# A change to a kernel

A Trainium2 kernel in Tile. Each change is traced through the code before it is run; then its result is given, and at the end why.

## The inputs

The reference program's inputs, by name, type and shape:

~~~text
x: float32 [6250, 256]
src: int32 [200000]
dst: int32 [200000]
edge_attr_3: float32 [200000, 3]
L0_gnn_W: float32 [256, 256]
L0_gnn_a_src: float32 [8, 32]
L0_gnn_a_dst: float32 [8, 32]
L0_gnn_edge_W: float32 [256, 3]
L0_gnn_edge_b: float32 [256]
L0_gnn_bias: float32 [256]
L0_mix_Wq: float32 [256, 256]
L0_mix_bq: float32 [256]
L0_mix_Wk: float32 [256, 256]
L0_mix_bk: float32 [256]
L0_mix_Wv: float32 [256, 256]
L0_mix_bv: float32 [256]
L0_mix_Wo: float32 [256, 256]
L0_mix_bo: float32 [256]
L0_mix_W1: float32 [256, 1024]
L0_mix_b1: float32 [1024]
L0_mix_W2: float32 [1024, 256]
L0_mix_b2: float32 [256]
L0_mix_ln1_g: float32 [256]
L0_mix_ln1_b: float32 [256]
L0_mix_ln2_g: float32 [256]
L0_mix_ln2_b: float32 [256]
L0_ffn_W1: float32 [256, 1024]
L0_ffn_b1: float32 [1024]
L0_ffn_Wg: float32 [1024, 8]
L0_ffn_bg: float32 [8]
L0_ffn_Wd: float32 [8, 1024, 256]
L0_ffn_bd: float32 [8, 256]
~~~

## The kernel

This version passes the check below. Parts that the changes do not touch are left out, as marked.

~~~python
import numpy as np
import concourse.bass as bass
import concourse.tile as tile
from concourse import mybir
from concourse.bass import ds
F32 = mybir.dt.float32
FR = mybir.dt.float32r
F16 = mybir.dt.float16
BF = mybir.dt.bfloat16
I32 = mybir.dt.int32
AF = mybir.ActivationFunctionType
ALU = mybir.AluOpType
AX = mybir.AxisListType
ET = mybir.EngineType
N = 6250
D = 256
# ... lines 17 to 19 left out
NG = 98
NGP = 104
NCP = NGP * 16
ROWC = 13
NSUB = 2 * NG
# ... lines 25 to 28 left out
WG = tuple(int(np.ceil(11.1 * (g + 1) / NG)) + 2 for g in range(NG))
WMAX = max(WG)
WIN = 113
AOFF = WIN - 1
ADUM = 6400
AROWS = ADUM + 256
COMB = ((74, 98), (50, 74), (23, 50), (10, 23), (0, 10))
NB = len(COMB)
PAIRS = tuple(((0,) if p == 24 else (47 - 2 * p, 48 - 2 * p)) for p in range(25))
# ... lines 38 to 44 stand in the diff
XROW = 1282
HID = 1024
NEXP = 8
def rows_of(v):
    return np.ascontiguousarray(np.repeat(v.reshape((4, 4) + v.shape[1:]).swapaxes(0, 1).reshape(v.shape), 8, axis=0))
def host_consts():
# ... lines 51 to 61 left out
    c["side"] = np.concatenate([cp[None, :] < k, cp[None, :] > k], 1).astype(np.float32)
# ... lines 63 to 78 left out
    for k, v in c.items():
        off[k] = (n, n + v.shape[1])
        n += v.shape[1]
        cols.append(v)
    return off, np.ascontiguousarray(np.concatenate(cols, 1).astype(np.float32))
COFF, CONSTS = host_consts()
def host_layout(i):
# ... lines 86 to 104 left out
    for t in range(ROWC):
# ... lines 106 to 112 left out
        rec.append(r.reshape(128, 448))
# ... lines 114 to 125 left out
    cg = [g0 for g0, _ in COMB if g0 > 0]
    a["bound"] = np.array([[first[16 * k] for k in cg] + [last[16 * k + 7] for k in cg] + [first[16 * k] for k in MBG[:-1]]], it)
    fj, lj = first[::8], slast
    ent = np.zeros((64, NB, 4), it)
# ... lines 130 to 136 left out
    a["ent"] = ent.reshape(64, NB * 4)
    a["entR"] = np.ascontiguousarray(ent[:, :, 0].T.reshape(1, NB * 64))
# ... lines 139 to 164 left out
    a["fbg"] = g("L0_ffn_bg").reshape(1, 8)
    a["fWd"] = np.ascontiguousarray(g("L0_ffn_Wd").reshape(8, 8, 128, D).transpose(0, 2, 1, 3).reshape(NEXP * 128, 8 * D))
    a["fbd"] = g("L0_ffn_bd")
    a["tokid"] = np.arange(NP, dtype=np.float32).reshape(NT, 128).T.copy()
    a["srcR"] = np.ascontiguousarray(srcp.reshape(NCP, 128))
    a["dstE"] = np.ascontiguousarray(ch)
# ... lines 171 to 183 stand in the diff
    def step(self, j):
        while True:
            if j["want"] is None:
                r = next(j["job"], None)
                if r is None:
                    j["dead"] = True
                    return False
                j["want"] = r
# ... lines 192 to 209 stand in the diff
                self.new.append(j["held"].pop(i))
            elif k == "take":
                i = next(i for i, h in enumerate(self.new) if h[0] == r[1])
                j.setdefault("held", []).append(self.new.pop(i))
            elif k == "ev":
                ks = r[1] if isinstance(r[1], list) else [r[1]]
                if any(e not in self.events for e in ks):
                    return False
                at = max(self.events[e] for e in ks)
                j["top"], j["base"] = max(j["top"], at), max(j["base"], at)
            elif k == "set":
                self.events[r[1]] = j["top"] + (r[2] if len(r) > 2 else 0)
                self.moved = True
            elif k == "spawn":
                self.spawn(r[1], r[2], j["top"])
# ... lines 225 to 228 left out
    def run(self):
        while self.jobs:
# ... lines 231 to 237 left out
            best = None
            for j in self.jobs:
# ... lines 240 to 242 left out
                ready = j["base"] if len(r) > 2 and r[2] == "i" else j["top"]
                cost = self.switch if len(r) > 3 and r[3] != self.table else 0
                key = (max(ready, self.free.get(r[0], 0)) + 3 * cost, j["rank"])
                if best is None or key < best[0]:
                    best = (key, j, ready, cost)
            if best is None:
                assert not self.jobs, ("stuck", [(j["rank"], j["want"]) for j in self.jobs])
                return
            (start, _), j, ready, cost = best
# ... lines 252 to 257 left out
            if self.log is not None:
                self.log.append((r[0], start, end, j["rank"], j["job"].__name__))
            self.used[r[0]] = self.used.get(r[0], 0) + r[1]
            j["base"] = ready
            j["top"] = max(j["top"], end + self.LAT[r[0]])
# ... lines 263 to 265 left out
class K:
    def __init__(self, ctx, nc, tc, A, out):
        self.ctx, self.nc, self.tc, self.A, self.out = ctx, nc, tc, A, out
        ec = ctx.enter_context
        self.cst = ec(tc.tile_pool(name="cst", bufs=1))
        self.ps = ec(tc.tile_pool(name="ps", bufs=1, space=bass.MemoryType.PSUM))
        self.dr = ec(tc.tile_pool(name="dr", bufs=1, space=bass.MemoryType.DRAM))
        self.plan = Plan(dict(zh=2, aT=2, nu=1, sm=1, d=2, tl=3))
    def c(self, name):
# ... lines 275 to 280 stand in the diff
        self.nc.scalar.activation(hi, src, AF.Copy)
        yield "V", 70 + 1.05 * n
        self.nc.vector.tensor_tensor(lo, src, hi.bitcast(F32) if hi.dtype == FR else hi, op=ALU.subtract)
    def rstd(self, wk, out, var, n, name):
        nc = self.nc
# ... lines 286 to 300 left out
    def first(self, wk):
        nc, A, cst, dr = self.nc, self.A, self.cst, self.dr
        V, S = nc.vector, nc.scalar
        S.preload_act_table_set("natural_log_exp_and_others")
        self.cs = cst.tile([128, CONSTS.shape[1]], F32, name="cs")
        self.ones = cst.tile([128, 128], F32, name="ones")
        V.memset(self.ones, 1.0)
        self.rs = cst.tile([128, NT], F32, name="rs")
        self.nmr = cst.tile([128, NT], F32, name="nmr")
        self.tab = dr.tile([TPAD, TROW], F32, name="tab")
        self.xt = dr.tile([NT, 128, 512], F32, name="xt")
        self.acc = dr.tile([AROWS, 264], F32, name="acc")
        self.fp = dr.tile([NSUB, 264], F32, name="fp")
        self.at = dr.tile([NGP, 36, 512], F32, name="at")
        self.grec = dr.tile([128, NGP, 56], I32, name="grec")
        self.reld = dr.tile([NCP * 128], F16, name="reld")
        self.mrow = dr.tile([NCP, 386], BF, name="mrow")
        self.mrefd = dr.tile([128, NG + 1, 2], F32, name="mrefd")
        self.base = dr.tile([NP, D], F32, name="base")
        self.iow = cst.tile([128, WMAX, 2], F16, name="iow")
        self.rel2 = cst.tile([128, NSUB], F32, name="rel2")
        self.mref = cst.tile([128, NG + 1, 2], F32, name="mref")
        self.flag = cst.tile([1, 1], I32, name="flag")
        self.est = cst.tile([128, 4, D], FR, name="estk")
        self.ad = cst.tile([128, 2], F32, name="ad")
# ... lines 326 to 332 stand in the diff
        V, S, PE = nc.vector, nc.scalar, nc.tensor
        W = wk.tile([128, 2, D], F32, name="Wn", bufs=1)
        WT = wk.tile([128, 2, D], F32, name="WTn", bufs=1)
        acol = wk.tile([128, 2, 2], F32, name="acol", bufs=1)
        yield "D", 600
# ... lines 338 to 345 left out
        V.scalar_tensor_tensor(sq, Wf, 1.0, Wf, op0=ALU.mult, op1=ALU.mult, accum_out=ss[:, 0:1])
# ... lines 347 to 350 left out
        yield ("get", "sm")
        yield "T", 200
        p = self.bank("sm")
        PE.matmul(p[:, 0:2], self.ones, ss, start=True, stop=True)
        t = wk.tile([128, 4], F32, name="p2t", bufs=1)
        b = wk.tile([128, 1], I32, name="p2b", bufs=1)
# ... lines 357 to 362 left out
        yield ("put", "sm")
# ... lines 364 to 370 left out
        V.tensor_single_scalar(b, t[:, 3:4].bitcast(I32), 0x7F800000, op=ALU.bitwise_and)
# ... lines 372 to 374 left out
        for m in range(2):
            yield ("get", "sm")
            pw = self.bank("sm")
# ... lines 378 to 383 left out
            yield ("put", "sm")
        self.weh = wk.tile([128, 2, 264], FR, name="weh", bufs=1)
        self.wel = wk.tile([128, 2, 264], FR, name="wel", bufs=1)
        yield from self.split(we, self.weh, self.wel, 528)
        yield ("set", "we")
    def p_stats(self, wk):
        nc, V = self.nc, self.nc.vector
# ... lines 391 to 398 left out
    def p_batch(self, wk, b, x):
        V = self.nc.vector
        yield ("ev", ("x", b))
        st = wk.tile([128, 7, 2], F32, name="st", bufs=3)
        bs = wk.tile([128, 7, 6], F32, name="bs", bufs=3)
# ... lines 404 to 409 left out
        sl = slice(7 * b, 7 * b + 7)
# ... lines 411 to 414 left out
            yield ("spawn", self.p_tile(wk, 7 * b + k, x[:, k, :]), 7 * b + k)
    def p_tile(self, wk, t, x):
        nc = self.nc
        V, S, PE = nc.vector, nc.scalar, nc.tensor
# ... lines 419 to 421 left out
        S.activation(xn, x, AF.Identity, bias=self.nmr[:, t:t + 1], scale=self.rs[:, t:t + 1])
# ... lines 423 to 452 left out
        V, S = nc.vector, nc.scalar
# ... lines 454 to 464 left out
        V.tensor_tensor(est, est, esa, op=ALU.add)
# ... lines 466 to 473 left out
    def p_index(self, wk):
        nc, A = self.nc, self.A
        V, S, P = nc.vector, nc.scalar, nc.gpsimd
# ... lines 477 to 498 left out
        V.tensor_tensor(self.rel2, sbr, cfs, op=ALU.subtract)
        V.tensor_tensor(self.rel2, self.rel2, pms, op=ALU.subtract)
        on2 = self.ones[0:96, 0:1].to_broadcast([96, 256])
        V.tensor_scalar(self.on2, on2, 1.0, None, op0=ALU.mult)
# ... lines 503 to 528 left out
    def p_block(self, wk, t):
        nc, A = self.nc, self.A
        V, S, P = nc.vector, nc.scalar, nc.gpsimd
# ... lines 532 to 549 left out
        V.tensor_tensor(rq, di, dc(3), op=ALU.subtract)
# ... lines 551 to 560 left out
        V.tensor_tensor(eq, eq, self.c("side").rearrange("p (n c) -> p n c", n=2)[:, :, None, :].to_broadcast([128, 2, 8, 16]), op=ALU.mult)
# ... lines 562 to 578 left out
        ne = wk.tile([128, 128], F32, name="n_jk", bufs=1)
# ... lines 580 to 607 left out
    def prologue(self, mx):
        self.dc = mx.tile([128, 6 * ROWC], I32, name="dc", bufs=1)
        self.bad = self.cst.tile([128, 20], F32, name="bad")
        with self.tc.tile_pool(name="su", bufs=2, side="right") as wk:
            self.first(wk)
            self.nc.scalar.dma_start(self.dc, self.A["dcols"])
            pl = self.plan
            pl.spawn(self.p_weights(wk), -1)
            pl.spawn(self.p_stats(wk), -2)
            pl.spawn(self.p_encoder(wk), 101)
            pl.spawn(self.p_index(wk), 102)
            pl.spawn(self.p_blocks(mx, (12, 11)), 100)
            pl.run()
    def edge_pools(self, wk):
        self.wk = wk
        self.ld, self.gt, self.st, self.oh, self.gi = {}, {}, {}, {}, {}
        self.npair = 0
        self.at4 = [self.wk.tile([128, 512], FR, name=f"at4{k}", bufs=1) for k in range(2)]
        z = self.wk.tile([128, 264], F32, name="z", bufs=1)
        self.nc.vector.memset(z, 0.0)
        self.nc.scalar.dma_start(self.acc.rearrange("(p a) f -> p a f", p=128), z[:, None, :].to_broadcast([128, AROWS // 128, 264]))
        for t in self.at4:
            self.nc.vector.tensor_scalar(t, z[:, 0:1].to_broadcast([128, 512]), self.c("one2"), None, op0=ALU.add)
    def e_loads(self):
        nc, wk = self.nc, self.wk
        t3 = self.tab.bitcast(F16).rearrange("n (s f) -> s n f", s=2)[:, :, 0:256]
        for i in range(NG):
# ... lines 635 to 649 left out
            for q in range(4):
                yield "D", 950
                v = nc.values_load(gi[0:1, 48 + q:49 + q], engines=[ET.SP], min_val=0, max_val=N,
                                   skip_runtime_bounds_check_because="destinations and the padding lie in 0..N")
# ... lines 654 to 668 left out
        nc, wk = self.nc, self.wk
# ... lines 670 to 702 left out
    def e_pair(self, i, q, j, n):
        nc, wk = self.nc, self.wk
        V, S, PE = nc.vector, nc.scalar, nc.tensor
        at4, rb, mk, hw, _ = self.ld[i]
# ... lines 707 to 715 left out
        at = self.st[i]
# ... lines 717 to 737 left out
    def e_softmax(self, i, prs):
        nc, wk = self.nc, self.wk
        g = NG - 1 - i
        V, S, PE = nc.vector, nc.scalar, nc.tensor
# ... lines 742 to 744 left out
        W = WG[g]
# ... lines 746 to 759 left out
        at = self.st.pop(i)
# ... lines 761 to 767 left out
        aT = wk.tile([128, 128], F32, name="a3")
        yield "V", 202
        V.scalar_tensor_tensor(aT, a1, 0.2, a1, op0=ALU.mult, op1=ALU.max)
        th = wk.tile([128, 2], F32, name="th")
        jk = wk.tile([128, 256], F32, name="jk", bufs=1)
# ... lines 773 to 795 left out
        V.tensor_tensor(d, aT, m, op=ALU.subtract)
# ... lines 797 to 800 left out
        S.activation(ex, d, AF.Exp, scale=self.invs)
        yield ("get", "sm")
        xp = self.bank("sm")
# ... lines 804 to 814 left out
        sl = wk.tile([128, 16, W, 8], F16, name="sl", bufs=1)
# ... lines 816 to 823 left out
    def e_aggregate(self, i, s, msk, eh, el, sh, sl):
        nc, wk = self.nc, self.wk
        V, S, PE = nc.vector, nc.scalar, nc.tensor
# ... lines 827 to 830 left out
        W = WG[g]
# ... lines 832 to 849 left out
        for h in range(2):
            yield ("get", "nu")
            nu = self.ps.tile([128, 8, W, 4], F32, name="nu", bufs=1)
# ... lines 853 to 883 left out
        v = nc.values_load(self.ld[i][4][0:1, 52 + s:53 + s], engines=[ET.Activation], min_val=0, max_val=N,
                           skip_runtime_bounds_check_because="destinations and the padding lie in 0..N")
# ... lines 886 to 888 left out
    def edges(self):
        pl = self.plan
# ... lines 891 to 894 left out
    def c_batch(self, wk, b):
        nc, A = self.nc, self.A
        V, S, PE, P = nc.vector, nc.scalar, nc.tensor, nc.gpsimd
# ... lines 898 to 939 left out
        P.indirect_dma_start(out=FR_[:nb], out_offset=None, in_=self.acc, in_offset=bass.IndirectOffsetOnAxis(ap=ix[:nb, 0:1], axis=0))
# ... lines 941 to 970 left out
        for k, R in enumerate((TR, FR_)):
            yield "V", 450
            V.tensor_tensor(R[:nb, 0:256].rearrange("p (h e) -> p h e", h=8), R[:nb, 0:256].rearrange("p (h e) -> p h e", h=8), rt[:nb, k, :, None].to_broadcast([nb, 8, 32]), op=ALU.mult)
            V.tensor_tensor(R[:nb, 256:264], R[:nb, 256:264], rt[:nb, k, :], op=ALU.mult)
        yield "V", 350
        V.tensor_tensor(TR[:nb], TR[:nb], FR_[:nb], op=ALU.add)
        yield ("get", "d")
# ... lines 978 to 984 left out
        yield "P", 1040
        P.indirect_dma_start(out=self.acc, out_offset=bass.IndirectOffsetOnAxis(ap=ix[:nb, 1:2], axis=0), in_=ro[:nb], in_offset=None)
        yield ("set", ("cb", b), 2500)
    def m_weight(self, wk, src, hi, lo, n):
        stg = wk.tile([128, 2048], F32, name="big", bufs=1)
        yield "D", 600
        self.nc.sync.dma_start(stg[:, 0:n], src)
        yield ("set", ("mw", id(hi)), 3000)
        yield ("ev", ("mw", id(hi)))
        st = stg[:, 0:n]
        yield "S", 90 + 0.9 * n
        self.nc.scalar.activation(hi, st, AF.Copy)
        yield "V", 70 + 1.05 * n
        self.nc.vector.tensor_tensor(lo, st, hi.bitcast(F32), op=ALU.subtract)
    def m_prep(self, wk):
        nc, A, V, S, PE, P = self.nc, self.A, self.nc.vector, self.nc.scalar, self.nc.tensor, self.nc.gpsimd
        yield ("ev", "blocks")
        self.wb = wk.tile([128, 2, 2048], FR, name="m_wb", bufs=1)
        self.wkv = [self.wb[:, s, 0:1024].rearrange("p (j f) -> p j f", j=2) for s in range(2)]
        for k, n in enumerate(("Wk", "Wv")):
            w = [self.wkv[s][:, :, 256 * k:256 * k + 256] for s in range(2)]
            yield from self.m_weight(wk, A[n], w[0], w[1], 512)
        br = wk.tile([128, 2048], F32, name="big", bufs=1)[0:96, 0:512]
        self.brow = wk.tile([96, 512], FR, name="m_brow", bufs=1)
# ... lines 1009 to 1012 left out
        yield "V", 300
        V.tensor_tensor(br[64:96, 0:256], br[64:96, 0:256], br[64:96, 256:512], op=ALU.add)
        yield "S", 500
        S.activation(self.brow, br, AF.Copy)
        yield "V", 1700
# ... lines 1018 to 1024 stand in the diff
        V.memset(self.kvacc, 0.0)
        for k in range(2):
            V.memset(self.vt[k], 1.0)
        yield ("spawn", self.x_weights(wk), 1070)
        for t in range(NT):
            if t >= 2:
                yield ("ev", ("a", t - 2))
            yield ("spawn", self.m_a(wk, t), 1000 + t)
        yield ("ev", [("a", NT - 1), ("a", NT - 2), "wd"])
# ... lines 1034 to 1039 left out
        wqo = wk.tile([128, 2, 2, 2, 256], FR, name="m_wqo", bufs=1)
# ... lines 1041 to 1044 left out
        yield from self.m_weight(wk, A["Wq"], f(wq[:, 0]), f(wq[:, 1]), 512)
        yield from self.m_weight(wk, A["Wo"], f(wo[:, 0]), f(wo[:, 1]), 512)
# ... lines 1047 to 1050 left out
        stg = wk.tile([128, 2048], F32, name="big", bufs=1)
        yield "D", 3000
        nc.sync.dma_start(stg, A["W1"])
# ... lines 1054 to 1062 left out
        for j in range(2):
            sj = stg[:, 1024 * j:1024 * j + 1024]
# ... lines 1065 to 1068 left out
        yield ("get", "d")
        d = self.bank("d")
        yield "T", 3500
        for m in range(8):
            for j in range(2):
                PE.matmul(d[:, m:m + 1], stg[:, 1024 * j + 128 * m:1024 * j + 128 * m + 128], lnc[:, 2 + j:3 + j], start=(j == 0), stop=(j == 1))
# ... lines 1075 to 1078 left out
        yield ("spawn", self.m_loads(wk), 1099)
        for p in range(25):
            if p >= 1:
                yield ("ev", ("b1", p - 1))
            yield ("spawn", self.m_b(wk, p), 1100 + p)
        yield ("ev", [("b", p) for p in range(25)])
        yield ("set", "mixed")
    def m_a(self, wk, t):
        nc = self.nc
        V, S, PE = nc.vector, nc.scalar, nc.tensor
# ... lines 1089 to 1106 left out
        S.activation(r, r, AF.Exp, scale=-1.0)
# ... lines 1108 to 1125 left out
    def norm(self, wk, y, sm, nt, name):
        V, S = self.nc.vector, self.nc.scalar
        jk = self.jk
# ... lines 1129 to 1139 left out
        S.activation(a(2), a(2), AF.Exp, scale=-0.5)
        yield "V", 80
        V.tensor_tensor(a(3), a(2), a(2), op=ALU.mult)
# ... lines 1143 to 1145 left out
        V.scalar_tensor_tensor(a(4), a(3), 1.5, a(2), op0=ALU.add, op1=ALU.mult)
        yield "V", 80
        V.tensor_tensor(a(5), a(4), a(0), op=ALU.mult)
# ... lines 1149 to 1164 left out
    def m_b(self, wk, p):
        nc = self.nc
        V, S, PE, P = nc.vector, nc.scalar, nc.tensor, nc.gpsimd
        nt, t0 = len(PAIRS[p]), PAIRS[p][0]
# ... lines 1169 to 1193 left out
        sm = wk.tile([128, 2], F32, name="m_sm", bufs=4)
        for t in range(nt):
# ... lines 1196 to 1206 left out
            at = wk.tile([128, 256], F32, name="m_at", bufs=1)
# ... lines 1208 to 1215 left out
            aT = wk.tile([128, 2, 2, 128], FR, name="m_aT", bufs=1)
# ... lines 1217 to 1243 left out
        xT = wk.tile([128, 2, 2, 256], FR, name="m_xT", bufs=1)
# ... lines 1245 to 1249 left out
        x1 = wk.tile([128, 2, 256], F32, name="m_x1", bufs=1)
# ... lines 1251 to 1269 left out
        sm = wk.tile([128, 2], F32, name="m_sm", bufs=4)
# ... lines 1271 to 1294 left out
    def pow2(self, wk, s, sq, name):
        nc, V, S = self.nc, self.nc.vector, self.nc.scalar
# ... lines 1297 to 1303 left out
        S.activation(t, t, AF.Exp, scale=0.5)
        yield "V", 300
        V.tensor_single_scalar(b, t.bitcast(I32), 0x7F800000, op=ALU.bitwise_and)
# ... lines 1307 to 1309 left out
    def x_weights(self, wk):
        nc, A = self.nc, self.A
        V, S, PE = nc.vector, nc.scalar, nc.tensor
# ... lines 1313 to 1316 left out
        for e in range(9):
            stg = wk.tile([128, 2048], F32, name="m_w2", bufs=1)
            jk = wk.tile([128, 2048], F32, name="m_wqo", bufs=1)
            yield "D", 600, "i"
            nc.sync.dma_start(stg, A["fWd"][128 * e:128 * e + 128] if e < 8 else A["fW1"])
            yield ("set", ("xw", e), 4000)
            yield ("ev", ("xw", e))
            for j in range(2):
                yield "S", 1050, "i"
                S.activation(jk[:, 0:1024], stg[:, 1024 * j:1024 * j + 1024], AF.Square, accum_out=sq[:, 2 * e + j:2 * e + j + 1], scale=1.0 if e < 8 else 32.0)
        yield "V", 100
        V.scalar_tensor_tensor(b[:, 8:16], b[:, 0:8], 2.0, b[:, 0:8], op0=ALU.mult, op1=ALU.mult, accum_out=sq[:, 18:19])
        yield ("get", "d")
# ... lines 1330 to 1337 left out
        wi = yield from self.pow2(wk, self.sw, t[:, 0:1], "x_pw")
        hi = yield from self.pow2(wk, self.sh, t[:, 1:2], "x_ph")
        yield "V", 80
        V.tensor_tensor(self.yi, wi, hi, op=ALU.mult)
        for e in range(8):
            stg = wk.tile([128, 2048], F32, name="m_w2", bufs=1)
            h = wk.tile([128, 2, 2048], F16, name="m_wqo", bufs=1)
            yield "D", 600, "i"
            nc.sync.dma_start(stg, A["fWd"][128 * e:128 * e + 128])
            yield ("set", ("xv", e), 4000)
            yield ("ev", ("xv", e))
            for j in range(2):
                sl = slice(1024 * j, 1024 * j + 1024)
                yield "S", 1050, "i"
                S.activation(h[:, 0, sl], stg[:, sl], AF.Copy, scale=self.sw)
                yield "V", 1200
                V.scalar_tensor_tensor(h[:, 1, sl], stg[:, sl], self.sw, h[:, 0, sl], op0=ALU.mult, op1=ALU.subtract)
            yield "D", 600
            nc.sync.dma_start(self.wdd[e], h.rearrange("p s f -> p (s f)"))
        zr = wk.tile([128, 2048], F32, name="m_w2", bufs=1)
        yield "V", 1400
# ... lines 1359 to 1381 stand in the diff
        nc.sync.dma_start(self.fwg.rearrange("p a b -> p (a b)"), A["fWg"])
        nc.sync.dma_start(self.fbg, A["fbg"].to_broadcast([128, 8]))
        nc.sync.dma_start(self.tok, A["tokid"])
        yield ("set", "xl", 3000)
        yield ("ev", "xl")
        for j in range(2):
            sj = slice(1024 * j, 1024 * j + 1024)
            yield "S", 1050, "i"
            S.activation(fw[:, 0, sj], stg[:, sj], AF.Copy)
            yield "V", 1150
            V.tensor_tensor(fw[:, 1, sj], stg[:, sj], fw[:, 0, sj].bitcast(F32), op=ALU.subtract)
# ... lines 1393 to 1423 stand in the diff
        nc.sync.dma_start(bs[:, 0:nt], self.base[128 * t0:128 * t0 + n].rearrange("(t p) f -> p t f", p=128))
        yield ("set", ("xa", p), 2500)
        yield ("ev", ("xa", p))
        r = wk.tile([128, 2, 8], F32, name="x_r", bufs=2)
        yield "V", 80
        V.tensor_scalar(r[:, 0:nt], ac[:, 0:nt, 256:264], 1e-10, None, op0=ALU.max)
# ... lines 1430 to 1434 left out
        x2 = ac[:, :, 0:256]
        V.tensor_tensor(x2[:, 0:nt].rearrange("p t (h e) -> p t h e", h=8), x2[:, 0:nt].rearrange("p t (h e) -> p t h e", h=8), r[:, 0:nt, :, None].to_broadcast([128, nt, 8, 32]), op=ALU.mult)
        sm = wk.tile([128, 2], F32, name="x_sm", bufs=4)
        for t in range(nt):
            yield "V", 340
            V.scalar_tensor_tensor(x2[:, t], x2[:, t], 1.0, bs[:, t], op0=ALU.mult, op1=ALU.add, accum_out=sm[:, t:t + 1])
        nq = yield from self.norm(wk, x2, sm, nt, "x_n")
        xn = bs
# ... lines 1443 to 1464 stand in the diff
            yield "T", 670, "i"
            k = 0
            for j in range(2):
                for s, w in ((0, 0), (0, 1), (1, 0)):
                    PE.matmul(d[:, 0:n], self.fw1[w][:, j, 128 * m:128 * m + 128], xT[:, s, j, 0:n], start=(k == 0), stop=(k == 5))
                    k += 1
            yield "S", 310, "", "g"
            S.activation(Hf[:, m, 0:n], d[:, 0:n], AF.Gelu, bias=self.fb1[:, m:m + 1])
            yield ("put", "d")
            if m % 4 == 3:
                u = m // 4
                hv = Hf[:, 4 * u:4 * u + 4, 0:n].rearrange("p m (t c) -> p t m c", t=nt)
                for t in range(nt):
                    yield "S", 90 + 460, "i"
                    S.activation(Hh[:, t, 4 * u:4 * u + 4], hv[:, t], AF.Copy, scale=self.sh)
# ... lines 1480 to 1494 stand in the diff
            for s, H in ((0, Hh), (1, Hl)):
# ... lines 1496 to 1502 stand in the diff
        yield ("get", "d")
        d = self.bank("d")
        yield "T", 860
        for t in range(nt):
            PE.matmul(d[:, 8 * t:8 * t + 8], ls[:, 128 * t:128 * t + 128], self.c("sel8"), start=True, stop=True)
# ... lines 1508 to 1510 left out
        sl = slice(0, nt)
        yield "V", 90
        V.tensor_tensor(q[:, 0, sl], d[:, 0:8 * nt].rearrange("p (t e) -> p t e", e=8), self.fbg[:, None, :].to_broadcast([128, nt, 8]), op=ALU.add)
        yield ("put", "d")
        yield "V", 90
        V.tensor_reduce(w[:, 0, sl], q[:, 0, sl], axis=AX.X, op=ALU.max)
        yield "V", 90
        V.tensor_tensor(q[:, 1, sl], q[:, 0, sl], b8(w[:, 0, sl]), op=ALU.subtract)
        yield "S", 130, "", "e"
        S.activation(q[:, 2, sl], q[:, 1, sl], AF.Exp)
        yield "V", 90, "i"
        V.tensor_scalar(q[:, 3, sl], q[:, 1, sl], 0.0, -8.0, op0=ALU.is_equal, op1=ALU.mult)
        yield "V", 90
        V.tensor_tensor(q[:, 3, sl], q[:, 3, sl], self.c("e8")[:, None, :].to_broadcast([128, nt, 8]), op=ALU.add)
        yield "V", 90
        V.tensor_reduce(w[:, 1, sl], q[:, 3, sl], axis=AX.X, op=ALU.min)
        yield "V", 90
        V.tensor_reduce(w[:, 2, sl], q[:, 2, sl], axis=AX.X, op=ALU.add)
        yield "V", 90
        V.tensor_scalar(w[:, 1, sl], w[:, 1, sl], 8.0, None, op0=ALU.add)
        yield "V", 90
        V.reciprocal(w[:, 5, sl], w[:, 2, sl])
        oh = wk.tile([128, 2, 8], BF, name="x_oh", bufs=2)
        yield "V", 90
        V.tensor_tensor(q[:, 4, sl], self.c("e8")[:, None, :].to_broadcast([128, nt, 8]), b8(w[:, 1, sl]), op=ALU.is_equal)
# ... lines 1536 to 1542 left out
        V.tensor_copy(oh[:, sl], q[:, 4, sl])
        if p:
            yield ("ev", ("xr", p - 1))
        yield ("get", "d")
        d = self.bank("d")
        yield "T", 60
        of = oh[:, sl].rearrange("p t e -> p (t e)")
        PE.matmul(d[:, 0:8 * nt], self.triB, of, start=True, stop=True)
        PE.matmul(d[:, 16:16 + 8 * nt], self.onB, of, start=True, stop=True)
        dv = d[:, 0:32].rearrange("p (k t e) -> p k t e", k=2, t=2)
        for t in range(nt):
            yield "V", 90
            V.tensor_tensor(q[:, 5, t], dv[:, 0, t], run, op=ALU.add)
            yield "V", 90
            V.tensor_tensor(run, run, dv[:, 1, t], op=ALU.add)
        yield ("put", "d")
        yield ("set", ("xr", p))
        yield "V", 90
        V.tensor_tensor(q[:, 5, sl], q[:, 5, sl], q[:, 4, sl], op=ALU.mult)
# ... lines 1562 to 1570 left out
        ix = wk.tile([128, 2], I32, name="x_ix", bufs=2)
        yield "V", 90
        V.tensor_copy(ix[:, sl], w[:, 4, sl])
        yield "V", 90
        V.tensor_copy(w[:, 3, sl], self.tok[:, t0:t0 + nt])
        for t in range(nt):
            yield "V", 70
            V.tensor_copy(XR[t][:, 1280:1282], w[:, 3::2, t])
        yield ("set", ("xi", p), 3000)
        yield ("ev", ("xi", p))
        for t in range(nt):
            yield "P", 1040
            P.indirect_dma_start(out=self.reg[rd], out_offset=bass.IndirectOffsetOnAxis(ap=ix[:, t:t + 1], axis=0), in_=XR[t][:, 0:XROW], in_offset=None,
                                 bounds_check=NEXP * REG[rd] - 1, oob_is_err=False)
        yield ("set", ("x1", p), 2500)
    def x_slots(self, wk, r):
        nc, A = self.nc, self.A
        V, S, PE = nc.vector, nc.scalar, nc.tensor
        f = wk.tile([128, 4, 8], F32, name="s_f")
        fi = wk.tile([128, 8], I32, name="s_fi")
        g = wk.tile([128, 2, 8], F32, name="s_g")
        h = wk.tile([128, 4], F32, name="s_h")
        pad = wk.tile([1, 8], I32, name="s_pad", bufs=2)
        st = wk.tile([1, 2, 128], I32, name="s_st", bufs=2)
        io = self.c("pcol")
        e8 = self.c("e8")
        run, reg, R = self.run[:, r], self.reg[r], REG[r]
        yield ("ev", [("x1", p) for p in range(*ROUND[r])])
        yield "V", 1700
        V.scalar_tensor_tensor(f[:, 0], e8, float(R), run, op0=ALU.mult, op1=ALU.add)
        V.tensor_copy(pad, f[0:1, 0])
        V.tensor_scalar(f[:, 0], run, 127.0, None, op0=ALU.add)
        V.tensor_copy(fi, f[:, 0])
        V.tensor_single_scalar(fi, fi, 7, op=ALU.arith_shift_right)
# ... lines 1605 to 1612 left out
        V.tensor_scalar(h[:, 3:4], h[:, 0:1], float(R), None, op0=ALU.mult)
        V.scalar_tensor_tensor(h[:, 3:4], h[:, 1:2], 128.0, h[:, 3:4], op0=ALU.mult, op1=ALU.add)
        V.tensor_scalar(h[:, 3:4], h[:, 3:4], float(-NEXP * R), None, op0=ALU.add)
        V.tensor_tensor(h[:, 3:4], h[:, 3:4], h[:, 2:3], op=ALU.mult)
        V.tensor_scalar(h[:, 3:4], h[:, 3:4], float(NEXP * R), None, op0=ALU.add)
        yield ("get", "d")
# ... lines 1619 to 1623 left out
        V.tensor_copy(st.rearrange("p a b -> p (a b)"), d[0:1, 0:256])
        yield ("put", "d")
        yield "D", 8000
        for e in range(8):
            v = nc.values_load(pad[0:1, e:e + 1], engines=[ET.SP], min_val=0, max_val=NEXP * R - 128,
                               skip_runtime_bounds_check_because="a region has room for all rows and 128 more")
# ... lines 1630 to 1669 stand in the diff
        V.scalar_tensor_tensor(bd, bd, xr[:, 257:258], xr[:, 0:256], op0=ALU.mult, op1=ALU.add)
        yield "P", 1040
        P.indirect_dma_start(out=self.out, out_offset=bass.IndirectOffsetOnAxis(ap=ti, axis=0), in_=bd, in_offset=None,
                             bounds_check=N - 1, oob_is_err=False)
        yield ("set", ("xs", n), 2000)
    def comb_chain(self, wk):
        for b in range(NB):
            yield from self.c_batch(wk, b)
    def general(self, wk):
        nc, A, tc = self.nc, self.A, self.tc
        V, S, PE, P, sy = nc.vector, nc.scalar, nc.tensor, nc.gpsimd, nc.sync
        st = self.dr.tile([AROWS, 272], F32, name="gst")
# ... lines 1682 to 1684 left out
        sy.dma_start(st.rearrange("(p a) f -> p a f", p=128), z[:, None, :].to_broadcast([128, AROWS // 128, 272]))
# ... lines 1686 to 1689 left out
        tf = self.tab.bitcast(F16)
        with tc.For_i(0, NCP, 1) as i:
            sr = wk.tile([128, 1], I32, name="g_sr", bufs=1)
            dc = wk.tile([128, 1], I32, name="g_dc", bufs=1)
            db = wk.tile([128, 128], I32, name="g_db", bufs=1)
            ea = wk.tile([128, 3], F32, name="g_ea", bufs=1)
            sy.dma_start(sr, A["srcR"][ds(i, 1), :].rearrange("o e -> e o"))
            sy.dma_start(dc, A["dstE"][ds(i, 1), :].rearrange("o e -> e o"))
            sy.dma_start(db, A["dstE"][ds(i, 1), :].to_broadcast([128, 128]))
            sy.dma_start(ea, A["attrE"][ds(i, 1), :].rearrange("o (e k) -> (o e) k", k=3))
# ... lines 1700 to 1702 left out
            P.indirect_dma_start(out=gs, out_offset=None, in_=self.tab, in_offset=bass.IndirectOffsetOnAxis(ap=sr, axis=0))
            P.indirect_dma_start(out=gd, out_offset=None, in_=self.tab, in_offset=bass.IndirectOffsetOnAxis(ap=dc, axis=0))
            P.indirect_dma_start(out=so, out_offset=None, in_=st, in_offset=bass.IndirectOffsetOnAxis(ap=dc, axis=0))
            hs = wk.tile([128, 264], F32, name="g_hs", bufs=1)
            hd = wk.tile([128, 264], F32, name="g_hd", bufs=1)
            for o, g in ((hs, gs), (hd, gd)):
                v = g.bitcast(F16)
# ... lines 1710 to 1742 left out
            wi = wk.tile([128, 1], I32, name="g_wi", bufs=1)
# ... lines 1744 to 1754 left out
            ag = self.bank("sm")
# ... lines 1756 to 1759 left out
            P.indirect_dma_start(out=st, out_offset=bass.IndirectOffsetOnAxis(ap=wi, axis=0), in_=sn, in_offset=None, bounds_check=AROWS - 1, oob_is_err=False)
        sy.dma_start(self.acc[AOFF:AOFF + NP], st[0:NP, 0:264])
    def fallback(self):
        nc, tc = self.nc, self.tc
        rv = nc.values_load(self.flag[0:1, 0:1], min_val=0, max_val=1 << 24, skip_runtime_bounds_check_because="a count of misplaced edges")
        with tc.If(rv > 0):
            with tc.tile_pool(name="gk", bufs=1) as wk:
# ... lines 1767 to 1791 stand in the diff
def kernel(**inputs):
    import concourse.bacc as bacc
    from concourse.bass_utils import run_bass_kernel_spmd
    nc = bacc.Bacc("TRN2", target_bir_lowering=False, num_devices=1)
    arrays = {"in_" + k: v for k, v in host_layout(inputs).items()}
# ... lines 1797 to 1802 left out
~~~

## The check

Each version is built for the chip and then run in the instruction-level simulator with its race detector on. The run must end, and the outputs must be finite and agree with the reference within bounds. A version can fail by a data race, a semaphore race, a deadlock, NaN or inf, wrong values, a read of memory that it has not written, or a refusal by the build. The simulator fills memory that was never written with NaN and refuses most reads of bytes that still belong to an earlier tile. Tile gives a tile its slot at its first write; tiles of one tag take their slots in the order in which the code first writes them, while other ready work may be reordered; a deadlock over slots is found when the kernel is built.

## Change 1, to the kernel above

~~~diff
--- before.py
+++ after.py
@@ -38,7 +38,7 @@
 MB = ((0, 10), (10, 18), (18, 23), (23, 24), (24, 25))
 MBG = tuple(g0 for g0, _ in COMB)
 MROW = tuple(128 * PAIRS[p1 - 1][0] for _, p1 in MB)
-ROUND = ((0, 23), (23, 25))
+ROUND = ((0, 10), (10, 20), (20, 25))
 RT = tuple(sum(len(PAIRS[p]) for p in range(*r)) for r in ROUND)
 REG = tuple(128 * (t + 1) for t in RT)
 NSLOT = tuple(t + 7 for t in RT)
@@ -171,13 +171,14 @@
     a["consts"] = CONSTS
     return a
 class Plan:
-    LAT = dict(T=280, S=180, V=140, P=200, D=0)
+    LAT = dict(T=500, S=400, V=300, P=200, D=0)
     switch = 1300
     def __init__(self, slots):
         self.free, self.jobs, self.events = {}, [], {}
         self.slots = {k: [0, [0] * n] for k, n in slots.items()}
         self.n, self.new, self.used, self.log = 0, [], {}, None
         self.table = "e"
+        self.also, self.got = [], {}
     def spawn(self, job, rank, at=0):
         self.n += 1
         self.jobs.append(dict(job=job, rank=(rank, self.n), base=at, top=at, want=None, dead=False))
@@ -192,18 +193,25 @@
             r = j["want"]
             k = r[0]
             if k == "get":
-                s = self.slots[r[1]]
-                at = s[1][s[0] % len(s[1])]
-                if at is None:
+                best = None
+                for name in [r[1]] + (self.also if r[1] == "d" else []):
+                    s = self.slots[name]
+                    at = s[1][s[0] % len(s[1])]
+                    if at is not None and (best is None or at < best[0]):
+                        best = at, name
+                if best is None:
                     return False
+                at, name = best
+                s = self.slots[name]
                 s[1][s[0] % len(s[1])] = None
-                j.setdefault("held", []).append((r[1], s[0] % len(s[1])))
+                j.setdefault("held", []).append((r[1], s[0] % len(s[1]), name))
                 s[0] += 1
+                self.got[r[1]] = name
                 j["top"], j["base"] = max(j["top"], at), max(j["base"], at)
             elif k == "put":
                 i = next(i for i, h in enumerate(j["held"]) if h[0] == r[1])
-                _, n = j["held"].pop(i)
-                self.slots[r[1]][1][n] = j["top"]
+                _, n, name = j["held"].pop(i)
+                self.slots[name][1][n] = j["top"]
                 self.moved = True
             elif k == "give":
                 i = next(i for i, h in enumerate(j["held"]) if h[0] == r[1])
@@ -275,6 +283,7 @@
         lo, hi = COFF[name]
         return self.cs[:, lo:hi]
     def bank(self, name):
+        name = self.plan.got.get(name, name)
         return self.ps.tile([128, 512], F32, name=name, bufs=len(self.plan.slots[name][1]))
     def split(self, src, hi, lo, n):
         yield "S", 90 + n
@@ -326,7 +335,8 @@
         self.invs = cst.tile([128, 1], F32, name="invs")
         self.on2 = cst.tile([96, 256], FR, name="on2")
         self.wdd = dr.tile([NEXP, 128, 4096], F16, name="wdd")
-        self.reg = [dr.tile([NEXP * REG[r] + 128, XROW], F32, name=f"reg{r}") for r in range(2)]
+        self.reg = [dr.tile([NEXP * REG[r] + 128, XROW], F32, name=f"reg{r}") for r in range(len(ROUND))]
+        self.jk = cst.tile([128, 256], F32, name="junk")
         self.sw, self.sh, self.yi = (cst.tile([128, 1], F32, name=k) for k in ("sw", "shd", "yi"))
     def p_weights(self, wk):
         nc, A = self.nc, self.A
@@ -1018,7 +1028,6 @@
         V.tensor_tensor(br, br, self.brow.bitcast(F32), op=ALU.subtract)
         V.tensor_scalar(br, br, self.c("r1")[0:96], None, op0=ALU.mult)
         V.scalar_tensor_tensor(self.brow, self.brow.bitcast(F32), self.c("r0")[0:96], br, op0=ALU.mult, op1=ALU.add)
-        self.jk = wk.tile([128, 256], F32, name="n_jk", bufs=1)
         self.kvacc = wk.tile([128, 2, 129], F32, name="m_kvacc", bufs=1)
         self.vt = [wk.tile([128, 2, 129], F32, name=f"m_vt{k}", bufs=1) for k in range(2)]
         yield "V", 300
@@ -1359,23 +1368,23 @@
         V.memset(zr[:, 0:XROW], 0.0)
         V.memset(zr[:, 1280:1281], 1.0e9)
         yield "D", 600
-        for r in range(2):
+        for r in range(len(ROUND)):
             nc.sync.dma_start(self.reg[r][NEXP * REG[r]:NEXP * REG[r] + 128], zr[:, 0:XROW])
         yield ("set", "wd", 3000)
     def x_prep(self, close):
         nc, A = self.nc, self.A
         V, S, PE = nc.vector, nc.scalar, nc.tensor
-        yield ("ev", "mixed")
+        yield ("ev", [("st", NG - 1, 0), ("st", NG - 1, 1)])
         close()
-        pool = self.tc.tile_pool(name="xm", bufs=1)
+        self.plan.also = ["zh", "aT", "nu", "sm"]
+        pool = self.tc.tile_pool(name="xm", bufs=1, side="right")
         wk = pool.__enter__()
         fw = wk.tile([128, 2, 2048], FR, name="x_fw")
-        stg = wk.tile([128, 2048], F32, name="x_H")
+        stg = wk.tile([128, 2048], F32, name="x_H", bufs=2)
         self.fb1 = wk.tile([128, 8], F32, name="x_b1")
         self.fwg = wk.tile([128, 8, 32], F32, name="x_wg")
         self.fbg = wk.tile([128, 8], F32, name="x_bg")
         self.tok = wk.tile([128, NT], F32, name="x_tok")
-        self.jk = wk.tile([128, 256], F32, name="x_jk")
         yield "D", 3000
         nc.sync.dma_start(stg, A["fW1"])
         nc.sync.dma_start(self.fb1, A["fb1"])
@@ -1393,31 +1402,47 @@
         self.fw1 = [fw[:, s].rearrange("p (j f) -> p j f", j=2) for s in range(2)]
         self.triB = wk.tile([128, 128], BF, name="x_tri")
         self.onB = wk.tile([128, 128], BF, name="x_on")
-        self.run = wk.tile([128, 2, 8], F32, name="x_run")
+        self.run = wk.tile([128, len(ROUND), 8], F32, name="x_run")
         yield "V", 360
         V.tensor_copy(self.triB, self.c("tri"))
         V.tensor_copy(self.onB, self.ones)
         V.memset(self.run, 0.0)
+        yield ("set", "xp")
         for b, (p0, p1) in enumerate(MB):
             yield ("ev", ("cb", b))
             for p in range(p0, p1):
-                if p >= 2:
-                    yield ("ev", ("x1", p - 2))
+                yield ("ev", ("b", p))
+                if p >= 3:
+                    yield ("ev", ("x1", p - 3))
                 yield ("spawn", self.x_first(wk, p), 2000 + p)
-                if p + 1 == ROUND[0][1]:
-                    yield ("spawn", self.x_slots(wk, 0), 2900)
-        yield from self.x_slots(wk, 1)
+        yield ("ev", "xdone")
+        pool.__exit__(None, None, None)
+    def x_rounds(self, close):
+        nc = self.nc
+        yield ("ev", ["mixed", "wd"])
+        close()
+        pool = self.tc.tile_pool(name="xs", bufs=1)
+        wk = pool.__enter__()
+        self.wd = wk.tile([128, 8, 2, 8, 256], F16, name="s_wd")
+        for e in range(8):
+            yield "D", 600
+            nc.sync.dma_start(self.wd[:, e].rearrange("p s m c -> p (s m c)"), self.wdd[e])
+        yield ("set", "xw", 4000)
+        yield ("ev", ["xp", "xw"])
+        for r in range(len(ROUND)):
+            yield from self.x_slots(wk, r)
         yield ("ev", [("xs", n) for n in range(sum(NSLOT))])
+        yield ("set", "xdone")
         pool.__exit__(None, None, None)
     def x_first(self, wk, p):
         nc = self.nc
         V, S, PE, P = nc.vector, nc.scalar, nc.tensor, nc.gpsimd
         nt, t0 = len(PAIRS[p]), PAIRS[p][0]
         n = 128 * nt
-        rd = next(r for r in range(2) if p < ROUND[r][1])
+        rd = next(r for r in range(len(ROUND)) if p < ROUND[r][1])
         run = self.run[:, rd]
-        ac = wk.tile([128, 2, 264], F32, name="x_ac", bufs=2)
-        bs = wk.tile([128, 2, 256], F32, name="x_bs", bufs=2)
+        ac = wk.tile([128, 2, 264], F32, name="x_ac", bufs=3)
+        bs = wk.tile([128, 2, 256], F32, name="x_bs", bufs=3)
         yield "D", 1200
         r0 = AOFF + 128 * t0
         nc.sync.dma_start(ac[:, 0:nt], self.acc[r0:r0 + n].rearrange("(t p) f -> p t f", p=128))
@@ -1443,22 +1468,22 @@
         for t in range(nt):
             yield "S", 310
             S.activation(xn[:, t], x2[:, t], AF.Identity, bias=nq[:, 5, t:t + 1], scale=nq[:, 4, t:t + 1])
-        if p:
-            yield ("ev", ("xT", p - 1))
+        if p >= 2:
+            yield ("ev", ("xT", p - 2))
         yield ("get", "d")
         d = self.bank("d")
         yield "T", 450
         for j in range(2):
             for t in range(nt):
                 PE.transpose(d[:, n * j + 128 * t:n * j + 128 * t + 128], xn[:, t, 128 * j:128 * j + 128], self.c("ident"))
-        xT = wk.tile([128, 2, 2, 256], FR, name="x_xT", bufs=1)
+        xT = wk.tile([128, 2, 2, 256], FR, name="x_xT", bufs=2)
         yield from self.split(d[:, 0:2 * n].rearrange("p (j c) -> p j c", j=2), xT[:, 0, :, 0:n], xT[:, 1, :, 0:n], 2 * n)
         yield ("put", "d")
-        if p:
-            yield ("ev", ("xh", p - 1))
-        Hh = wk.tile([128, 2, 8, 128], F16, name="x_Hh", bufs=1)
-        Hl = wk.tile([128, 2, 8, 128], F16, name="x_Hl", bufs=1)
-        Hf = wk.tile([128, 2048], F32, name="x_H", bufs=1).rearrange("p (m c) -> p m c", m=8)
+        if p >= 2:
+            yield ("ev", ("xh", p - 2))
+        Hh = wk.tile([128, 2, 8, 128], F16, name="x_Hh", bufs=2)
+        Hl = wk.tile([128, 2, 8, 128], F16, name="x_Hl", bufs=2)
+        Hf = wk.tile([128, 2048], F32, name="x_H", bufs=2).rearrange("p (m c) -> p m c", m=8)
         for m in range(8):
             yield ("get", "d")
             d = self.bank("d")
@@ -1480,15 +1505,15 @@
                     yield "V", 610
                     V.scalar_tensor_tensor(Hl[:, t, 4 * u:4 * u + 4], hv[:, t], self.sh, Hh[:, t, 4 * u:4 * u + 4], op0=ALU.mult, op1=ALU.subtract)
         yield ("set", ("xT", p))
-        if p:
-            yield ("ev", ("x1", p - 1))
+        if p >= 2:
+            yield ("ev", ("x1", p - 2))
         yield ("get", "d")
         lg = self.bank("d")
         yield "T", 900
         for u in range(2):
             for v in range(4):
                 PE.matmul(lg[32 * v:32 * v + 32, 0:n], self.fwg[:, 4 * u + v, :], Hf[:, 4 * u + v, 0:n], start=(u == 0), stop=(u == 1), tile_position=(0, 32 * v))
-        XR = [wk.tile([128, XROW + 6], F32, name=f"x_XR{t}", bufs=1) for t in range(nt)]
+        XR = [wk.tile([128, XROW + 6], F32, name=f"x_XR{t}", bufs=2) for t in range(nt)]
         for t in range(nt):
             yield "S", 310, "i"
             S.activation(XR[t][:, 1024:1280], x2[:, t], AF.Copy)
@@ -1496,7 +1521,7 @@
                 yield "D", 600, "i"
                 nc.sync.dma_start(XR[t][:, 512 * s:512 * s + 512].bitcast(F16).rearrange("p (m c) -> p m c", m=8), H[:, t].rearrange("p m c -> p (m c)"), transpose=True)
         yield ("set", ("xh", p))
-        ls = wk.tile([128, 256], F32, name="x_ls", bufs=1)
+        ls = wk.tile([128, 256], F32, name="x_ls", bufs=2)
         yield "S", 275
         S.activation(ls[:, 0:n], lg[:, 0:n], AF.Copy)
         yield ("put", "d")
@@ -1630,40 +1655,38 @@
             nc.sync.dma_start(reg[ds(v, 128)], reg[NEXP * R:NEXP * R + 128])
         for k in range(NSLOT[r]):
             n = k + sum(NSLOT[:r])
-            if n >= 2:
-                yield ("ev", ("xs", n - 2))
+            if n >= 3:
+                yield ("ev", ("xs", n - 3))
             yield ("spawn", self.x_slot(wk, r, k, n, st), 3000 + n)
     def x_slot(self, wk, r, k, n, st):
         nc, A = self.nc, self.A
         V, S, PE, P = nc.vector, nc.scalar, nc.tensor, nc.gpsimd
         reg, R = self.reg[r], REG[r]
-        HT = wk.tile([128, 2, 8, 128], F16, name="s_HT", bufs=2)
-        wd = wk.tile([128, 2, 8, 256], F16, name="s_wd", bufs=2)
-        xr = wk.tile([128, 258], F32, name="s_xr", bufs=2)
-        bd = wk.tile([128, 256], F32, name="s_bd", bufs=2)
-        yield "D", 3000
-        e = nc.values_load(st[0:1, 1, k:k + 1], engines=[ET.SP], min_val=0, max_val=NEXP - 1,
-                           skip_runtime_bounds_check_because="made from the counts of the experts")
-        nc.sync.dma_start(wd.rearrange("p s m c -> p (s m c)"), self.wdd[ds(e, 1)])
-        v = nc.values_load(st[0:1, 0, k:k + 1], engines=[ET.SP], min_val=0, max_val=NEXP * R,
-                           skip_runtime_bounds_check_because="made from the counts of the experts")
+        HT = wk.tile([128, 2, 8, 128], F16, name="s_HT", bufs=3)
+        xr = wk.tile([128, 258], F32, name="s_xr", bufs=3)
+        bd = wk.tile([128, 256], F32, name="s_bd", bufs=3)
+        why = "made from the counts of the experts"
+        yield "D", 2000
+        v = nc.values_load(st[0:1, 0, k:k + 1], engines=[ET.SP], min_val=0, max_val=NEXP * R, skip_runtime_bounds_check_because=why)
         nc.sync.dma_start(HT.rearrange("p a b c -> p (a b) c"), reg.bitcast(F16)[ds(v, 128)][:, 0:2048], transpose=True)
+        nc.sync.dma_start(xr, reg[ds(v, 128)][:, 1024:1282])
+        e = nc.values_load(st[0:1, 1, k:k + 1], engines=[ET.SP], min_val=0, max_val=NEXP - 1, skip_runtime_bounds_check_because=why)
         nc.sync.dma_start(bd, A["fbd"][ds(e, 1)].to_broadcast([128, 256]))
-        nc.sync.dma_start(xr, reg[ds(v, 128)][:, 1024:1282])
-        yield ("set", ("sl", n), 6000)
+        yield ("set", ("sl", n), 4000)
         yield ("ev", ("sl", n))
         yield ("get", "d")
         d = self.bank("d")
-        yield "T", 2650
+        yield "T", 2850
+        e = nc.values_load(st[0:1, 1, k:k + 1], engines=[ET.PE], min_val=0, max_val=NEXP - 1, skip_runtime_bounds_check_because=why)
         q = 0
         for m in range(8):
             for s, w in ((0, 0), (0, 1), (1, 0)):
-                PE.matmul(d[:, 0:256], HT[:, s, m, :], wd[:, w, m, :], start=(q == 0), stop=(q == 23))
+                PE.matmul(d[:, 0:256], HT[:, s, m, :], self.wd[:, ds(e, 1), w, m, :], start=(q == 0), stop=(q == 23))
                 q += 1
         yield "V", 340
         V.scalar_tensor_tensor(bd, d[:, 0:256], self.yi, bd, op0=ALU.mult, op1=ALU.add)
         yield ("put", "d")
-        ti = wk.tile([128, 1], I32, name="s_ti", bufs=2)
+        ti = wk.tile([128, 1], I32, name="s_ti", bufs=3)
         yield "V", 70
         V.tensor_copy(ti, xr[:, 256:257])
         yield "V", 340
@@ -1767,25 +1790,28 @@
                 self.general(wk)
             self.plan0, pl = self.plan, Plan({k: len(v[1]) for k, v in self.plan.slots.items()})
             self.plan = pl
-            for k in ["mixed"] + [("cb", b) for b in range(NB)]:
+            for k in ["mixed", "wd"] + [("cb", b) for b in range(NB)] + [("b", p) for p in range(25)] + [("st", NG - 1, s) for s in range(2)]:
                 pl.events[k] = 0
             pl.spawn(self.x_prep(lambda: None), 2000)
+            pl.spawn(self.x_rounds(lambda: None), 2900)
             pl.run()
 def body(nc, tc, A, out):
     from contextlib import ExitStack
     with ExitStack() as ctx:
         o = K(ctx, nc, tc, A, out)
         ctx.enter_context(tc.manual_schedule())
-        mix = tc.tile_pool(name="mx", bufs=1)
-        mx = mix.__enter__()
-        o.prologue(mx)
-        with tc.tile_pool(name="wk", bufs=2, side="right") as wk:
-            o.edge_pools(wk)
+        with tc.tile_pool(name="cm", bufs=1) as cm:
+            mix = tc.tile_pool(name="mx", bufs=1)
+            mx = mix.__enter__()
+            o.prologue(mx)
+            edge = tc.tile_pool(name="wk", bufs=2, side="right")
+            o.edge_pools(edge.__enter__())
             o.edges()
             o.plan.spawn(o.p_blocks(mx, tuple(range(10, -1, -1))), 0)
-            o.plan.spawn(o.comb_chain(wk), 500)
+            o.plan.spawn(o.comb_chain(cm), 500)
             o.plan.spawn(o.m_prep(mx), 1000)
-            o.plan.spawn(o.x_prep(lambda: mix.__exit__(None, None, None)), 2000)
+            o.plan.spawn(o.x_prep(lambda: edge.__exit__(None, None, None)), 2000)
+            o.plan.spawn(o.x_rounds(lambda: mix.__exit__(None, None, None)), 2900)
             o.plan.run()
         o.fallback()
         return o
~~~

### Trace

1. Hunks in order.
- `ROUND` goes from two rounds to three. `RT`, `REG` and `NSLOT` follow.
- `Plan.LAT` grows, and `also` and `got` appear.
- `get` may serve a "d" request from another PSUM tag. `put` unpacks three fields. `bank` maps the name through `got`.
- `reg` has one DRAM tile per round. `jk` moves from `mx` and `xm` to `cst` as "junk".
- `x_prep` waits for the last edge events instead of "mixed", and `xm` opens on the right. `x_H` gets two slots.
- `x_rounds` is new: it closes `mx`, opens `xs` and loads `s_wd`.
- `x_first` has three jobs in flight, and its gates on `xT`, `xh` and `x1` move from p-1 to p-2.
- `x_slot` has three in flight, reads `self.wd` with a PE register, and drops its own `wd`.
- `fallback` seeds more events. `body` adds pool `cm` for the combine and closes the edge pool from `x_prep`.

2. Numbers of the rounds. `PAIRS[24]` is `(0,)`, the other 24 have two tiles, so the total is 49. `RT` = (20, 20, 9), `REG` = (2688, 2688, 1280), `NSLOT` = (27, 27, 16), sum 70. Eight experts over 20 tiles need at most 20 + 7 blocks of 128, which is 27. The `st` tile has 128 columns, so 27 fits. `run` is `[128, 3, 8]`, and `rd` scans `range(len(ROUND))`. At p = 9 rd = 0, at p = 10 rd = 1, at p = 24 rd = 2. The pad loop writes the 128 rows after `NEXP * REG[r]` for all three, before "wd". The counts are consistent.

3. Is a held entry ever unpacked with the wrong length? `get` appends `(r[1], index, name)`; `give` and `take` move the whole entry and match on `h[0]`; `put` finds by `h[0]` and returns the slot of `name`. The printed paths agree. For a "d" request served from "sm", `self.slots["sm"]` is set to None and advanced, so a later "sm" request sees it as busy.

4. Can `got` be stale when `bank("d")` runs? `step` keeps running a job after a successful `get` until that job yields a resource, stops at an event or a `get` it cannot have yet, or ends. In `x_first`, `x_slot` and `m_prep` the line after `yield ("get", "d")` is `d = self.bank("d")` or `lg = self.bank("d")`, so no other job intervenes. `p_weights` has a "T" yield between, but asks for "sm", and `got["sm"]` is always "sm". The lines after `get` in `x_slots`, `x_weights` and `c_batch` are left out, so they decide nothing here.

5. PSUM size. `zh`+`aT`+`nu`+`sm`+`d` is 2+2+1+1+2 = 8, which is all banks as the Trainium skill gives them, and `bank` keeps each tag's buffer count. "tl" is not in `also`. `nu` tiles hold 8·W·4 words; the largest W is ceil(11.1)+2 = 14, so 448 words, and a `[128, 512]` fp32 tile is one 2 KiB bank too. No growth.

6. Plan-level cycles. `x_prep` waits for `("st", NG-1, 0)` and `1`, then per pair `("cb", b)`, `("b", p)`, `("x1", p-3)`. `x_rounds` waits for "mixed" and "wd", then "xp" and "xw". "mixed" needs only `m_b`, "xp" is set before the pair loop, and `x_slots(0)` needs x1 of pairs 0 to 9, which `x_prep` spawns. `x_prep` ends on "xdone", set after all 70 `xs`. No circle. `"xw"` and `("xw", e)` are different keys.

7. Slots in `x_first`, first trips. Pairs 0, 1 and 2 may start together. `x_ac` and `x_bs` have 3 slots; pair 3 is gated by `("x1", 0)`, after the last copy from `x2`. `x_xT`: pair 2 waits for `("xT", 0)`, set after the last FFN matmul of pair 0. `x_Hh`, `x_Hl`, `x_H`: pair 2 waits for `("xh", 0)`, set after the gate matmuls and transposes are emitted. `x_XR`, `x_ls`, `x_oh`, `x_ix`: pair 2 waits for `("x1", 0)`, after the scatter. Middle pair 12 and last pair 24 (one tile) follow the same gates. These hold.

8. `x_r` stays at two slots, and its first write has no gate. Could pair 2 write it before pair 0's last read? The loads are spaced at least 1200 on "D", so pair 2 comes at least 2400 after pair 0, and pair 0 needs only a max, the two left-out ops between and one multiply. When V is backed up, `key` ties on time and the lower rank wins. Pair 0 is through first on this plan. The tiles of `norm` and `q`, `w` are in left-out lines; their slot counts are not visible.

9. `jk`. One `cst` tile "junk" serves `m_b` and `x_first`. It is scratch, both users are tracked by Tile, and `first` creates it before either. The old `m_prep` and `x_prep` lines are gone together with their pools, so no reference to a closed pool remains.

10. Pool lifetimes. `comb_chain` now uses `cm`, which outlives both `wk` and `mx`, so closing the edge pool does not remove its tiles. `mx` closes only after "mixed" and "wd", the last users (`m_b`, `x_weights`). `xs` then stands on the left above `cm` and closes before `cm` does. `cm` gets tiles after `mx` opened, as `cst` does for "bad". Its default of one buffer replaces two; `c_batch` runs one batch after another, and its tile lines are left out.

11. Space. `xm` is about 94 KiB (`x_fw` 16, `x_H` 16, `Hh`+`Hl` 16, `XR` about 20, `xT` 8, `ac`+`bs` about 12, rest small). `xs` is 64 KiB for `s_wd` plus 12 for `HT` and about 8.5 more. Together that is near 180 KiB of the about 208 the Trainium skill calls usable; `cst` and `cm` are not fully printed, so no exact total can be formed.

12. `x_slot`. `HT`, `xr`, `bd` and `ti` have three slots and slot n waits for `("xs", n-3)`, set after the scatter that reads `bd` and `ti`: n = 3 waits for 0, n = 30 for 27, n = 69 for 66. `st` has two slots; round 2 reuses round 0's after round 1's spawns have passed `xs` of all round 0 slots.

13. The new operand. `self.wd[:, ds(e, 1), w, m, :]` is `[128, 1, 256]` fp16 with a partition step of one row, moving into 256 fp32 columns of one bank. `e` is loaded for `ET.PE` from `st`, written by V in `x_slots` before the spawn, and lies in 0..7. `self.wd` is filled for e = 0..7 from `wdd` in the same `p (s m c)` order as the old per-slot load. `wdd` is complete before "wd", which `x_rounds` waits for. The arithmetic is unchanged.

14. DMA transposes. Both `x_first` and `x_slot` issue theirs from `nc.sync`, which is one stream in the Trainium skill's sense, so the two-stream corruption does not arise.

15. Fallback. The new Plan has the seeded events "mixed", "wd", all `cb` and `b`, and the two `st` of NG-1. "xp", "xw" and "xdone" are set by the two jobs spawned there. `wdd`, `reg` padding and "junk" persist.

16. Weighing. No printed line leads to a fault. The riskiest new access is the register-indexed `self.wd` read by PE, closed by `yield ("ev", ["xp", "xw"])` and the tracked loads. The remaining doubt is slot counts in left-out lines (`norm`, `q`, `w`, `c_batch`), which would show as a deadlock at build. The forecast is a pass.

Verdict before the run: it passes the check (chance of passing: 64 in 100).

### Result

The version passed the check.

## Why change 1 passed

A near version deadlocked:

~~~text
DeadlockException: Deadlock detected!
Tile x_XR0_49708 (needed by I-49710, InstActivation from kernel.py::1519) is waiting for a slot of tag 'x_XR0' (without tag= or offset=, a tile's tag is its name) of pool 'xm' (bufs=1); all of that tag's slots are held by x_XR0_49694.
If the tiles on a line above must be live at the same time, raise bufs= for their tag or give some of them another tag.
  line 1825, in kernel: with tile.TileContext(nc) as tc:
~~~

From that version to this one:

~~~diff
--- before.py
+++ after.py
@@ -1514,5 +1514,5 @@
             for v in range(4):
                 PE.matmul(lg[32 * v:32 * v + 32, 0:n], self.fwg[:, 4 * u + v, :], Hf[:, 4 * u + v, 0:n], start=(u == 0), stop=(u == 1), tile_position=(0, 32 * v))
-        XR = [wk.tile([128, XROW + 6], F32, name=f"x_XR{t}", bufs=1) for t in range(nt)]
+        XR = [wk.tile([128, XROW + 6], F32, name=f"x_XR{t}", bufs=2) for t in range(nt)]
         for t in range(nt):
             yield "S", 310, "i"
~~~

The near version broke at the staging tile `XR` in `x_first`. The change lets a pair pass `if p >= 2: yield ("ev", ("x1", p - 2))`, so pair p may write `XR` while pair p-1 is still short of its scatter. `x1` is set only after the loop with `P.indirect_dma_start(..., in_=XR[t][:, 0:XROW], ...)`, the last reader. Two pairs can therefore hold each name at once, never three: pair p+1 waits for pair p-1. `bufs=2` covers exactly that.

The near version keeps the p-2 gate but has `bufs=1`. Its message names the first writer, an `InstActivation`, likely `S.activation(XR[t][:, 1024:1280], x2[:, t], AF.Copy)`, waiting for tag `x_XR0` of pool `xm` while `x_XR0_49694` holds the only slot. The likely circle is that the order is fixed by `tc.manual_schedule()`, and instructions of the holding pair that must run before its release stand behind the blocked copy; the message does not name them.

The rule, from the code and the message: slots of a tag must be at least the number of its tiles live together. Before the change the gate was `("x1", p - 1)`, so one slot was enough.

On a chip. No chip run of this version is shown, and a pass in the simulator leaves that open.

The trace in hindsight. The forecast was right. Step 7 decided it: it paired the p-2 gate with the doubled tags and placed the event that `XR`'s gate waits for after the scatter. Step 6 is false in "needs only `m_b`": before setting "mixed", `m_prep` also waits for "blocks", the `("a", …)` events and "wd"; none of these depends on `x_rounds`, so no circle follows. Step 9 is false in "together with their pools": only the two `jk` lines go, while the pools `mx` and `xm` stay in the code; its conclusion holds because "junk" lies in `cst`. The other recounted figures hold: 49 tiles, 27 + 27 + 16 = 70, 448 words, 8 banks. Step 8 rested on cost estimates of the plan, and steps 4, 10 and 11 partly on left-out lines; the pass settles those doubts for the build and the simulator.

To carry over. When an event gate between pipelined jobs is loosened from p-1 to p-2, check every tag written behind that gate and read before its event is set: it now needs two slots if two of its tiles can then be live together.
